# A change to a kernel

A Trainium2 kernel in raw Bass. Each change is traced through the code before it is run; then its result is given, and at the end why.

## The inputs

From the reference program:

~~~python
kernel_name = 'mk_recurrent_d2_jaxref_r8_2af2d1'
~~~

The reference program's inputs, by name, type and shape:

~~~text
L0_attn_x: float32 [8, 512, 128]
L0_attn_Wq: float32 [128, 128]
L0_attn_bq: float32 [128]
L0_attn_Wk: float32 [128, 128]
L0_attn_bk: float32 [128]
L0_attn_Wv: float32 [128, 128]
L0_attn_bv: float32 [128]
L0_attn_Wp: float32 [128, 128]
L0_attn_bp: float32 [128]
L0_ffn_gate_w: float32 [128, 8]
L0_ffn_w_gate: float32 [8, 128, 256]
L0_ffn_w_up: float32 [8, 128, 256]
L0_ffn_w_down: float32 [8, 256, 128]
L0_ffn_ws_gate: float32 [128, 256]
L0_ffn_ws_up: float32 [128, 256]
L0_ffn_ws_down: float32 [256, 128]
L1_attn_Wq: float32 [256, 128]
L1_attn_Wk: float32 [256, 128]
L1_attn_Wv: float32 [128, 128]
L1_attn_Wo: float32 [128, 128]
L1_ffn_cn_w1: float32 [128, 128]
L1_ffn_cn_b1: float32 [128]
L1_ffn_cn_w2: float32 [128, 64]
L1_ffn_cn_b2: float32 [64]
L1_ffn_cn_w3: float32 [64, 32]
L1_ffn_cn_b3: float32 [32]
L1_ffn_cn_w4: float32 [32, 1]
L1_ffn_cn_b4: float32 [1]
L1_ffn_gc_w1: float32 [128, 64]
L1_ffn_gc_b1: float32 [64]
L1_ffn_gc_w2: float32 [64, 32]
L1_ffn_gc_b2: float32 [32]
L1_ffn_gc_w3: float32 [32, 1]
L1_ffn_gc_b3: float32 [1]
L1_ffn_adaptive_range: float32 [1]
~~~

## The kernel

This version passes the check below. Parts that the changes do not touch are left out, as marked.

~~~python
from contextlib import ExitStack
import numpy as np
import concourse.bass as bass
from concourse import mybir
F32 = mybir.dt.float32
BF16 = mybir.dt.bfloat16
F32R = mybir.dt.float32r
U32 = mybir.dt.uint32
I32 = mybir.dt.int32
ALU = mybir.AluOpType
ACT = mybir.ActivationFunctionType
AX_X = mybir.AxisListType.X
P = 128
C = 128
B, T = 8, 512
# ... lines 16 to 44 left out
def wait(engine, semaphore, count):
    if isinstance(count, int) and count <= 0:
        return
    engine.wait_ge(semaphore, count)
# ... lines 49 to 84 left out
        S = {}
# ... lines 86 to 140 left out
def scale_rows(dve, S, c):
    for t in range(TT * c, TT * (c + 1)):
        last = dve.tensor_scalar(S["s"][:, t, :], S["x"][:, t, :], S["mean_var"][:, t, 0:1], S["rstd"][:, t:t + 1], ALU.subtract, ALU.mult)
# ... lines 144 to 152 left out
def attention0(nc, io, S):
    scale = DH ** -0.5
    PROBS = 12
    with ExitStack() as ctx:
# ... lines 157 to 160 left out
        full = [sb(f"full{i}", [P, T]) for i in range(2)]
        parts = [sb(f"parts{i}", [P, 2, T], F32R) for i in range(2)]
# ... lines 163 to 173 left out
        yT = full[0]
# ... lines 175 to 181 left out
        before = [sb(f"before{i}", [P, HALF + NT, E]) for i in range(2)]
# ... lines 183 to 194 left out
        signed, summed, meaned, differed = sem("signed"), sem("summed"), sem("meaned"), sem("differed")
# ... lines 196 to 202 left out
        inverted, scaled, offset = sem("inverted"), sem("scaled"), sem("offset")
# ... lines 204 to 211 left out
        filled = sem("filled")
# ... lines 213 to 268 left out
        def wait_bank(engine, n):
            if n >= 3 and units[n - 3][0:2] == ("gather", B - 1):
                wait(engine, last_read, units[n - 3][2] + 1)
            else:
                wait(engine, unit_read, n - 2)
# ... lines 274 to 278 left out
        def _(sp):
            def spread(b, op):
# ... lines 281 to 285 left out
                for n, pair in enumerate(HALVES):
                    sp.dma_start(S["spread"][b % 2][op, :, n].rearrange("r m t -> m r t"), parts[op][:, pair[op], :].bitcast(F32)).then_inc(written, 16)
# ... lines 288 to 384 left out
        def _(pool):
# ... lines 386 to 414 left out
            def split_one(b, op, done):
                f, pt = full[op], parts[op]
                wait(pool, unit_read, unit_no["qk", b, op] + 1)
                if b >= 1:
                    wait(pool, written, WRITES * b)
                pool.tensor_copy(pt[:, 0, :], f[:, :]).then_inc(high, 1)
                wait(pool, high, 2 * b + op if b else 1)
                pool.tensor_tensor(pt[:, 1, :], f[:, :], pt[:, 0, :], ALU.subtract).then_inc(done, 1)
            def binarise_rest():
# ... lines 424 to 426 left out
                pool.tensor_tensor(diff[:, two, :], sign[:, two, :], w[:, two, :], ALU.subtract).then_inc(laid_out, 1)
# ... lines 428 to 435 left out
            for i in range(2):
# ... lines 437 to 441 left out
                pool.memset(va[i][:, :, 1::2, 2 * DH + 1:2 * DH + 2], 1.0).then_inc(filled, 1)
# ... lines 443 to 447 left out
            split_one(0, 0, split_q)
            split_one(1, 0, split_q)
            split_one(1, 1, split_k)
# ... lines 451 to 478 left out
            for s in range(LAST):
# ... lines 480 to 487 left out
                if s in FIRST_QK_AT:
                    split_one(LEAD - 1, FIRST_QK_AT.index(s), (split_q, split_k)[FIRST_QK_AT.index(s)])
                if t - 1 in GATHER_AT and b >= 1:
                    scale_rows(b - 1, GATHER_AT.index(t - 1))
                for op in projected_at(b, t):
                    split_one(b + LEAD, op, (split_q, split_k)[op])
# ... lines 494 to 728 left out
        def _(act):
            def read_qk(b, op):
# ... lines 731 to 736 left out
                act.activation(full[op][:, :], bank_of(n)[:, :], ACT.Identity, bias=S["bqk"][:, op:op + 1]).then_inc(unit_read, 1)
# ... lines 738 to 831 left out
            act.wait_ge(filled, 1)
# ... lines 833 to 887 left out
        def _(dve):
# ... lines 889 to 902 left out
            def scale(c):
                dve.wait_ge(inverted, c + 1)
                for t in range(TT * c, TT * (c + 1)):
                    last = dve.tensor_scalar(x[:, t, :], x[:, t, :], mean_var[:, t, 0:1], rstd[:, t:t + 1],
                                             ALU.subtract, ALU.mult)
# ... lines 908 to 912 left out
            def binarise():
                two = slice(0, 2)
                dve.wait_ge(signed, 1)
                dve.tensor_tensor(diff[:, two, :], sign[:, two, :], w[:, two, :], ALU.subtract).then_inc(differed, 1)
                dve.wait_ge(summed, 1)
                dve.tensor_scalar(alpha[:, 4:6], alpha[:, two], 1.0 / C, None, ALU.mult).then_inc(meaned, 1)
                dve.wait_ge(differed, 1)
# ... lines 920 to 944 left out
            dve.tensor_copy(parts[1][:, 0, :], full[1][:, :]).then_inc(first_high, 1)
            dve.wait_ge(first_high, 1)
            dve.tensor_tensor(parts[1][:, 1, :], full[1][:, :], parts[1][:, 0, :], ALU.subtract).then_inc(split_k, 1)
# ... lines 948 to 959 left out
            dve.wait_ge(filled, 2)
# ... lines 961 to 996 left out
            def choose(n):
# ... lines 998 to 1000 left out
                elif n == 3:
                    dve.wait_ge(route_step, 1)
                    dve.tensor_tensor(shifted[:, :, :], prob[:, :, :], over(top), ALU.subtract).then_inc(route_step, 1)
# ... lines 1004 to 1116 left out
def moe(nc, io, S):
# ... lines 1118 to 1121 left out
    with ExitStack() as ctx:
# ... lines 1123 to 1159 left out
        EARLY = slice(0, TT * (B - 3))
# ... lines 1161 to 1269 left out
        def _(act):
# ... lines 1271 to 1293 left out
            act.activation(S["root"][:, EARLY], S["vare"][:, EARLY], ACT.Sqrt).then_inc(S["rooted"], 1)
# ... lines 1295 to 1299 left out
        def _(dve):
# ... lines 1301 to 1336 left out
            for n in range(ALL):
# ... lines 1338 to 1342 left out
                elif v in ADD_AT:
# ... lines 1344 to 1350 left out
                    if c == B - 2:
                        dve.wait_ge(measured, 2 * (B - 3))
                        dve.tensor_scalar(S["vare"][:, EARLY], S["mean_var"][:, EARLY, 1], EPS_LN, None, ALU.add).then_inc(S["rooted"], 1)
                    if 1 <= c < B - 1:
                        finish(c - 1)
                elif v == 2 * B - 2:
                    dve.wait_ge(S["rooted"], ROOTED)
                    dve.reciprocal(S["rstd"][:, EARLY], S["root"][:, EARLY]).then_inc(S["rooted"], 1)
                    finish(B - 2)
            finish(B - 1)
def second_layer(nc, io, S):
    CYCLES = 3
    D2, D3 = C // 2, C // 4
    GROUP = 4
    SLOTS = CYCLES * B // GROUP
    ALL = SLOTS * GROUP
    with ExitStack() as ctx:
# ... lines 1368 to 1371 left out
        full = [sb(f"full{i}", [P, T]) for i in range(2)]
        rest = sb("rest", [P, T])
        parts = [sb(f"parts{i}", [P, 3, T], BF16) for i in range(4)]
# ... lines 1375 to 1406 left out
        zeroed, filled = sem("zeroed"), sem("filled")
        qk_mm, qk_read, qk_cast = sem("qk_mm"), sem("qk_read"), sem("qk_cast")
        differed, split = sem("differed"), sem("split")
# ... lines 1410 to 1420 left out
        scaled, turned, stored = S["scaled"], S["turned"], S["stored"]
# ... lines 1422 to 1433 left out
        EARLY = ((0, 1), (2,), (3,), (), (4, 5), (6,), (7,))
# ... lines 1435 to 1444 left out
        def wait_now(engine, n):
            if n < B:
                wait(engine, stored, n + 1)
            else:
                wait(engine, updated[n % 2], (n - B) // 2 + 1)
        ROUNDS = 10
        QK_AT, CAST_AT, GATHER_AT, TURN_AT, PROJECT_AT, VALUES_AT = (1, 4, 7, 9), (2, 5, 8, 9), (2, 3), 5, 6, 8
        def qk_at(n):
            return (3,) + QK_AT[1:] if n == 0 else QK_AT
        def cast_at(n):
            return (4,) + CAST_AT[1:] if n == 0 else CAST_AT
        def pieces(u):
            g, r = 2 * (u // 5), u % 5
            if r < 2:
                return ((g + r, 0, 0),)
            if r < 4:
                return ((g + r - 2, 3, 0), (g + r - 2, 1, P))
            return ((g, 2, 0), (g + 1, 2, 2 * P))
        def columns(piece):
            g, kt, at = piece
            return slice(at, at + T - kt * P)
        def by_pairs(a):
            return a.rearrange("p t (c two j) s -> p (t c) two j s", two=2, j=GH)
        def by_strips(a):
            return a.rearrange("p (c s) -> p c s", s=STRIP)[:, :, 0:2 * (DH + 1)]
        @block.sync
        def _(sp):
            def stage(b, par, half, op):
                done = stack_b if half else stack_a
                wait(sp, done, STACK * (b - 1))
                wait(sp, split, 4 * b + 2 * half + op + 1)
                sp.dma_start(S["staged"][par][half, op].rearrange("s d h t -> (d h) s t"), parts[2 * half + op][:, :, :]).then_inc(staged, 16)
            def stack(b, par, half, ops=range(2)):
                done = stack_b if half else stack_a
                wait(sp, staged, 32 * (2 * b + half + 1))
                wait(sp, s_mm, 4 * ROUNDS * (b - 2) + 2 * ROUNDS * (half + 1))
                heads = slice(8 * half, 8 * half + 8)
                for op in ops:
                    for first, end in RUNS[op]:
                        part = PAIRS[first][op]
                        src = S["staged"][par][half, op, part:part + end - first].rearrange("s d h t -> (s d) h t")
                        sp.dma_start((qs, ks)[op][par][DQ1 * first:DQ1 * end, heads, :], src).then_inc(done, 16)
            def store(b):
                wait(sp, so_out, 16 * b)
                wait(sp, so_done, b + 1)
                sp.dma_start(io["out"][b].rearrange("(t p) c -> p t c", p=P), so[:, :, :]).then_inc(so_out, 16)
            def swap(n):
                t = n % B
                wait_now(sp, n)
                if n < B:
                    wait(sp, turned, n + 1)
                sp.dma_start(swapped[0:D2, t, :], now(n)[D2:C, :]).then_inc(swap_in[t], 16)
                sp.dma_start(swapped[D2:C, t, :], now(n)[0:D2, :]).then_inc(swap_in[t], 16)
            for n in range(ALL):
                if n == B:
                    stage(0, 0, 0, 0)
                    stage(0, 0, 0, 1)
                swap(n)
                if n in (B + 1, B + 2):
                    stack(0, 0, 0, (n - B - 1,))
                if n in (B + 5, B + 6):
                    stage(0, 0, 1, n - B - 5)
                if n in (B + 8, B + 9):
                    stack(0, 0, 1, (n - B - 8,))
            for half in range(2):
                stage(1, 1, half, 0)
                stage(1, 1, half, 1)
                stack(1, 1, half)
            for i in range(B):
                for half in range(2):
                    if i + 2 < B:
                        stage(i + 2, i % 2, half, 0)
                        stage(i + 2, i % 2, half, 1)
                    if i >= 1 and half == 0:
                        store(i - 1)
                    if i + 2 < B:
                        stack(i + 2, i % 2, half)
            for pair in range(2):
                wait(sp, so_out, 16 * (B - 1 + pair))
                wait(sp, so_done, B + pair)
# ... lines 1525 to 1540 stand in the diff
                wait(pool, c_mm, 2 * (b - 1))
                for t in range(3):
                    two = by_pairs(va[par])[:, 2 * t:2 * t + 2, :, :, :].rearrange("p c two j s -> p c two (j s)")
                    pool.tensor_tensor(earlier[par][:, t, :].rearrange("p (c n) -> p c n", c=2), two[:, :, 0, :], two[:, :, 1, :], ALU.add).then_inc(summed, 1)
                for t in range(1, 3):
                    wait(pool, summed, 5 * b + 2 + t)
                    pool.tensor_tensor(earlier[par][:, t, :], earlier[par][:, t, :], earlier[par][:, t - 1, :], ALU.add).then_inc(summed, 1)
            def lay_values():
                for i in range(2):
                    pool.memset(va[i][:, :, :, :].bitcast(U32), 0).then_inc(zeroed, 1)
                pool.wait_ge(zeroed, 2)
                for i in range(2):
# ... lines 1553 to 1572 stand in the diff
        def _(pe):
            def q_k(b, par, k):
                half, op = k // 2, k % 2
                w = S["wk1T"] if op else S["wq1T"]
                wait(pe, qk_read, 4 * b + k)
                to = S["misc"] if b < 2 else misc2
                pe.matmul(to[:, :], w[:, half * P:(half + 1) * P], S["xnT"][:, T * b:T * (b + 1)], start=True, stop=True).then_inc(qk_mm, 1)
            def values(b, par):
                for t in range(TT):
                    last = pe.matmul(misc[:, t * P:(t + 1) * P], S["xnT"][:, T * b + t * P:T * b + (t + 1) * P], S["wv1T"],
                                     start=True, stop=True)
                last.then_inc(v_mm, 1)
            def score(b, par, u, j):
                n = 4 * u + j
                if u == 0 and j == 0:
                    wait(pe, stack_a, STACK * (b + 1))
                if u == ROUNDS // 2 and j == 0:
                    wait(pe, stack_b, STACK * (b + 1))
                if b == 0 and u == 0:
                    wait(pe, (lay[1], lay[3], lay[3], lay[3])[j], (ALL // 2, ALL - 1, ALL - 3, ALL - 2)[j])
                wait(pe, squared, 4 * ROUNDS * b + n - 3)
                for piece in pieces(u):
                    g, kt, at = piece
                    last = pe.matmul(quad[:, n % 4, columns(piece)], ks[par][:, GH * g + j, kt * P:(kt + 1) * P],
                                     qs[par][:, GH * g + j, kt * P:T], start=True, stop=True)
                last.then_inc(s_mm, 1)
            def weigh(b, par, u):
                wait(pe, masked, ROUNDS * b + u + 1)
                if u % 5 == 0:
                    wait(pe, o_read, 2 * b + u // 5)
                if u == 0:
                    wait(pe, v_read, 2 * b + 2)
                for piece in pieces(u):
                    g, kt, at = piece
                    for j in range(GH):
                        last = pe.matmul(av[STRIP * j:STRIP * (j + 1), kt * P:T], va[par][:, kt, GH * g + j, :],
                                         probs[:, (4 * ROUNDS * b + 4 * u + j) % 12, columns(piece)], start=(u % 5 == 0),
                                         stop=(u % 5 == 4 and piece == pieces(u)[-1]), skip_group_check=True)
                last.then_inc(av_mm, 1)
            def gather(b, par, pair):
                if b == B - 1 and pair == 1:
                    wait(pe, o_read, 2 * B + 1)
                if pair == 0:
                    wait(pe, v_read, 2 * min(b + 2, B))
                    wait(pe, o_read, 2 * b + 2)
                    wait(pe, summed, 5 * b + 5)
                else:
                    wait(pe, gate_read, B)
                    wait(pe, prod_done, b)
                for k in range(2):
                    t = 2 * pair + k
                    for half in range(2):
                        at = k * WIDE + half * P
                        last = pe.matmul(gather_bank[pair][:, at:at + P], osb[par][:, half, t * P:(t + 1) * P], S["ident"], is_transpose=True,
                                         start=(k == 0 and half == 0), stop=True, skip_group_check=True)
                    if t >= 1:
                        last = pe.matmul(by_strips(gather_bank[pair][:, k * WIDE:(k + 1) * WIDE]), S["ones"], by_strips(earlier[par][:, t - 1, :]),
                                         start=False, stop=True, skip_group_check=True)
                last.then_inc(c_mm, 1)
            def turn_y(b):
                wait(pe, yn_done, 2 * b + 2)
                for t in range(TT):
                    last = pe.transpose(misc[:, t * P:(t + 1) * P], yn[:, t, :], S["ident"])
                last.then_inc(yt_mm, 1)
            def project(b):
                wait(pe, yt_read, b + 1)
                for t in range(TT):
                    last = pe.matmul(S["misc"][:, t * P:(t + 1) * P], yT[:, t * P:(t + 1) * P], S["wo1T"],
                                     start=True, stop=True)
                last.then_inc(pr_mm, 1)
            def turn_gate(t):
                pe.wait_ge(gated, t + 1)
                wait(pe, gate_read, t)
                wait(pe, qk_read, 8)
                for m in range(TT):
                    last = pe.transpose(S["misc"][:, m * P:(m + 1) * P], gate[t % 2][:, m * P:(m + 1) * P], S["ident"])
                last.then_inc(gate_mm, 1)
            def main(i, par, n):
                for u in range(ROUNDS):
                    for j in range(GH):
# ... lines 1653 to 1718 left out
            for k in range(SLOTS + 1):
                n = GROUP * k
                more = k < SLOTS
# ... lines 1722 to 1729 left out
                if not more:
                    for c in EARLY[k]:
# ... lines 1732 to 1748 left out
                if more:
# ... lines 1750 to 1752 left out
                    elif k >= 2:
                        for c in EARLY[k][:-1]:
# ... lines 1755 to 1762 left out
                if more:
                    if k >= 1:
                        for c in EARLY[k][-1:]:
# ... lines 1766 to 1793 left out
        def _(act):
            def read_qk(b, k):
                half, op = k // 2, k % 2
                wait(act, qk_mm, 4 * b + k + 1)
                wait(act, split, 4 * b + k - 1)
                act.activation(full[op][:, :], (S["misc"] if b < 2 else misc2)[:, :], ACT.Copy).then_inc(qk_read, 1)
# ... lines 1800 to 1823 left out
            def main(i, par, n):
                for u in range(ROUNDS):
                    squares(i, u)
                    if n == 0 and u == 1:
                        for c in EARLY[SLOTS]:
# ... lines 1829 to 1867 left out
            for k in range(SLOTS + 1):
                n = GROUP * k
                more = k < SLOTS
                if more:
                    layer1(n)
                if k == 0:
                    store_tile(act, S, 1)
                    store_tile(act, S, 2)
                    read_qk(0, 0)
                if k == 1:
                    store_tile(act, S, 6)
                if k >= 1:
                    layer3(k - 1)
                if more:
                    layer1(n + 1)
                if k == 0:
                    store_tile(act, S, 3)
                if k == 1:
                    store_tile(act, S, 7)
                if k >= 1:
                    layer4(n - GROUP)
                    layer4(n - GROUP + 1)
                if k == 1:
                    context_net(0)
                if more:
                    layer2(2 * k)
                    if k == 1:
                        context_net(1)
                    elif k >= 2:
                        for c in EARLY[k][:-1]:
                            read_qk(c // 4, c % 4)
                    layer1(n + 2)
                    if k == 1:
                        context_net(2)
                    if k == 0:
                        store_tile(act, S, 4)
                        read_qk(0, 1)
                    layer1(n + 3)
                if k >= 1:
                    layer4(n - GROUP + 2)
                    layer4(n - GROUP + 3)
                if more:
                    layer2(2 * k + 1)
                    if k >= 1:
                        for c in EARLY[k][-1:]:
                            read_qk(c // 4, c % 4)
                if k == 0:
                    store_tile(act, S, 5)
            for i in range(B):
                main(i, i % 2, i)
            def read_last(pair):
                two = slice(2 * P * pair, 2 * P * (pair + 1))
                wait(act, av_mm, ROUNDS * B - 1 + pair)
                wait(act, c_mm, 2 * (B - 2))
                act.activation(osb[1][:, 1, two], av[:, two], ACT.Copy).then_inc(o_read, 1)
            def read_yT_last(pair):
                two = slice(2 * P * pair, 2 * P * (pair + 1))
                wait(act, yt_mm, B + pair)
                wait(act, pr_mm, B - 1)
                act.activation(yT[:, two], bank[pair][:, two], ACT.Copy).then_inc(yt_read, 1)
            read_last(0)
            read_last(1)
            read_yT_last(0)
            read_yT_last(1)
        @block.vector
        def _(dve):
            def cast(b, k):
                half, op = k // 2, k % 2
                wait(dve, qk_read, 4 * b + k + 1)
                wait(dve, staged, 32 * (2 * b + half - 1))
                dve.tensor_copy(parts[k][:, 0, :], full[op][:, :]).then_inc(qk_cast, 1)
            def mask(b, u):
                at = 4 * ((ROUNDS * b + u) % 3)
                wait(dve, squared, 4 * ROUNDS * b + 4 * u + 4)
                if u % 5 < 2:
                    blocks, triangles = probs[:, at:at + 4, 0:P], S["tri"][:, None, :].broadcast_to([P, GH, P])
                elif u % 5 < 4:
                    blocks, triangles = probs[:, at:at + 4, 0:2 * P], S["two_tri"][:, None, :].broadcast_to([P, GH, 2 * P])
                else:
                    blocks = probs[:, at:at + 4, :].rearrange("p j (m q) -> p (j m) q", q=P)[:, 0::2, :]
                    triangles = S["tri"][:, None, :].broadcast_to([P, 2 * GH, P])
                dve.scalar_tensor_tensor(out=blocks, in0=blocks, scalar=1.0, in1=triangles, op0=ALU.add, op1=ALU.mult).then_inc(masked, 1)
            def read_v_heads(b, par):
                wait(dve, v_mm, b + 1)
                wait(dve, av_mm, ROUNDS * (b - 1))
                wait(dve, summed, 5 * (b - 1))
                got = misc[:, :].rearrange("p (t two j d) -> p t two j d", two=2, j=GH, d=DH)
                dve.tensor_copy(by_pairs(va[par])[:, :, 0, :, 0:DH], got[:, :, 0, :, :]).then_inc(v_read, 1)
                dve.tensor_copy(by_pairs(va[par])[:, :, 1, :, DH + 1:2 * DH + 1], got[:, :, 1, :, :]).then_inc(v_read, 1)
            def divide(b, pair):
                c = 2 * b + pair + 1
                wait(dve, c_mm, c)
                m = gather_bank[pair][:, :].rearrange("p (c j s) -> p c j s", j=GH, s=STRIP)
                dve.tensor_scalar(den[:, :, :, :], m[:, :, :, DH:2 * DH + 2:DH + 1], 2 * EPS_L1, None, ALU.add).then_inc(floored, 1)
                wait(dve, floored, c)
                dve.reciprocal(rden[:, :, :, :], den[:, :, :, :]).then_inc(rec, 1)
                wait(dve, rec, c)
                if pair == 0:
                    wait(dve, so_done, b)
                rows = yn[:, 2 * pair:2 * pair + 2, :].rearrange("p k (c two j d) -> p (k c) two j d", two=2, j=GH, d=DH)
                for two in range(2):
                    last = dve.tensor_tensor(rows[:, :, two, :, :], m[:, :, :, (DH + 1) * two:(DH + 1) * two + DH],
                                             rden[:, :, :, two, None].broadcast_to([P, 2 * H // 8, GH, DH]), ALU.mult)
                last.then_inc(yn_done, 1)
            def result(b):
                wait(dve, pr_mm, b + 1)
                dve.tensor_tensor(prod[:, :, :], S["misc"][:, :].rearrange("p (t c) -> p t c", t=TT), S["s"][:, TT * b:TT * (b + 1), :], ALU.mult).then_inc(prod_done, 1)
                wait(dve, prod_done, b + 1)
                wait(dve, so_out, 16 * b)
                dve.tensor_tensor(so[:, :, :], prod[:, :, :], S["x"][:, TT * b:TT * (b + 1), :], ALU.add).then_inc(so_done, 1)
            def main(i, par, n):
                for u in range(ROUNDS):
                    if n >= 1 or u >= 1:
                        mask(i, u)
                    if n == 0 and u == 1:
                        for c in LAST:
                            cast(c // 4, c % 4)
                    if n == 0 and u >= 2:
                        read_gate(u - 2)
                    if n <= 5 and u in cast_at(n):
                        cast(i + 2, cast_at(n).index(u))
                    if u in GATHER_AT and n >= 1:
                        divide(i - 1, GATHER_AT.index(u))
                    if u == PROJECT_AT and n >= 1:
                        result(i - 1)
                    if u == VALUES_AT and n <= 6:
                        read_v_heads(i + 1, 1 - par)
            def read_gate(t):
                dve.wait_ge(gate_mm, t + 1)
                dve.tensor_copy(S["s"][:, TT * t:TT * (t + 1), :], S["misc"][:, :].rearrange("p (m c) -> p m c", m=TT)).then_inc(gate_read, 1)
            def refine():
                wait(dve, S["rooted"], VARIED)
                dve.tensor_scalar(rstd[:, LATE].bitcast(I32), S["vare"][:, LATE].bitcast(I32), -0.5, MAGIC, ALU.mult, ALU.add).then_inc(S["rooted"], 1)
                dve.tensor_scalar(S["root"][:, LATE], S["vare"][:, LATE], -0.5, None, ALU.mult).then_inc(S["rooted"], 1)
                for k in range(NEWTON):
                    at = VARIED + 2 + 3 * k
                    dve.wait_ge(S["rooted"], at)
                    dve.tensor_tensor(S["step"][:, LATE], rstd[:, LATE], rstd[:, LATE], ALU.mult).then_inc(S["rooted"], 1)
                    dve.wait_ge(S["rooted"], at + 1)
                    dve.tensor_tensor(S["step"][:, LATE], S["step"][:, LATE], S["root"][:, LATE], ALU.mult).then_inc(S["rooted"], 1)
                    dve.wait_ge(S["rooted"], at + 2)
                    dve.scalar_tensor_tensor(out=rstd[:, LATE], in0=S["step"][:, LATE], scalar=1.5, in1=rstd[:, LATE],
                                             op0=ALU.add, op1=ALU.mult).then_inc(S["rooted"], 1)
            for c in (1, 2, 3):
                scale_rows(dve, S, c)
            for t in range(LATE.start, NT):
                last = dve.bn_stats(out=S["stats"][:, t, :], in_=S["x"][:, t, :])
            last.then_inc(g_vec, 1)
            dve.wait_ge(g_vec, MEASURED)
            for t in range(LATE.start, NT):
                last = dve.bn_aggr(out=mean_var[:, t, :], in_=S["stats"][:, t, :])
            last.then_inc(g_vec, 1)
            dve.wait_ge(g_vec, JOINED)
            dve.tensor_scalar(S["vare"][:, LATE], mean_var[:, LATE, 1], EPS_LN, None, ALU.add).then_inc(S["rooted"], 1)
            scale_rows(dve, S, 4)
            refine()
# ... lines 2024 to 2031 stand in the diff
            dve.tensor_scalar(half[:, 2:3], bias[:, AR:AR + 1], 0.3, S["sign"], ALU.mult, ALU.mult)
            dve.tensor_scalar(half[:, 3:4], bias[:, AR:AR + 1], 0.7, S["sign"], ALU.mult, ALU.mult)
            dve.tensor_scalar(half[:, 4:5], S["sign"], 0.1, None, ALU.mult).then_inc(g_vec, 1)
            wait(dve, stored, B)
            dve.tensor_scalar(context[:, :], S["means"][:, :], 1.0 / T, None, ALU.mult).then_inc(g_vec, 1)
            dve.wait_ge(g_vec, HALVED)
            dve.tensor_scalar(half[:, 5:6], half[:, 2:3], half[:, 2:3], TINY * TINY, ALU.mult, ALU.is_lt).then_inc(g_vec, 1)
            dve.wait_ge(g_vec, SMALL)
            dve.tensor_scalar(half[:, 6:7], half[:, 5:6], 2 * TINY, half[:, 2:3], ALU.mult, ALU.add).then_inc(g_vec, 1)
            dve.wait_ge(g_vec, RANGE)
            dve.reciprocal(half[:, 7:8], half[:, 6:7]).then_inc(g_vec, 1)
            dve.wait_ge(g_act, 3)
            dve.tensor_scalar(base[:, :], gt[:, :], half[:, 3:4], half[:, 4:5], ALU.mult, ALU.add).then_inc(g_vec, 1)
            dve.wait_ge(g_vec, BASE)
            dve.tensor_scalar(base[:, :], base[:, :], half[:, 7:8], None, ALU.mult).then_inc(g_vec, 1)
            dve.wait_ge(g_vec, RATIO)
            def product(n):
                t = n % B
                wait(dve, lay[3], n + 1)
                dve.wait_ge(swap_in[t], 32 * (n // B + 1))
                wait(dve, updated[n % 2], n // 2)
                dve.scalar_tensor_tensor(out=delta[n % 2], in0=twist[n % GROUP], scalar=base[:, t:t + 1], in1=swapped[:, t, :],
                                         op0=ALU.add, op1=ALU.mult).then_inc(delta_done, 1)
            def update(n):
                wait(dve, delta_done, n + 1)
                t = n % B
                dve.scalar_tensor_tensor(out=out[t // GROUP][:, t % GROUP, :], in0=delta[n % 2], scalar=half[:, 6:7], in1=now(n),
                                         op0=ALU.mult, op1=ALU.add).then_inc(updated[n % 2], 1)
            for n in range(0, ALL, 2):
                if n == ALL - GROUP:
                    read_v_heads(0, 0)
                if n == ALL - 2:
                    mask(0, 0)
                product(n)
                product(n + 1)
                update(n)
                update(n + 1)
# ... lines 2069 to 2074 stand in the diff
                two, at = slice(2 * pair, 2 * pair + 2), slice(TT * (B - 1) + 2 * pair, TT * (B - 1) + 2 * pair + 2)
                wait(dve, pr_mm, B + pair)
                dve.tensor_tensor(prod[:, two, :], quad[:, pair, 0:2 * P].rearrange("p (t c) -> p t c", t=2), S["s"][:, at, :], ALU.mult)\
                   .then_inc(prod_done, 1)
                wait(dve, prod_done, B + pair)
                wait(dve, so_out, 16 * (B - 1))
                dve.tensor_tensor(so[:, two, :], prod[:, two, :], S["x"][:, at, :], ALU.add).then_inc(so_done, 1)
            divide(B - 1, 0)
            divide(B - 1, 1)
            result_last(0)
            result_last(1)
_INS = ["L0_attn_x", "L0_attn_Wq", "L0_attn_bq", "L0_attn_Wk", "L0_attn_bk", "L0_attn_Wv", "L0_attn_bv", "L0_attn_Wp",
        "L0_attn_bp", "L0_ffn_gate_w", "L0_ffn_w_gate", "L0_ffn_w_up", "L0_ffn_w_down", "L0_ffn_ws_gate",
        "L0_ffn_ws_up", "L0_ffn_ws_down", "L1_attn_Wq", "L1_attn_Wk", "L1_attn_Wv", "L1_attn_Wo", "L1_ffn_cn_w1",
        "L1_ffn_cn_b1", "L1_ffn_cn_w2", "L1_ffn_cn_b2", "L1_ffn_cn_w3", "L1_ffn_cn_b3", "L1_ffn_cn_w4",
        "L1_ffn_cn_b4", "L1_ffn_gc_w1", "L1_ffn_gc_b1", "L1_ffn_gc_w2", "L1_ffn_gc_b2", "L1_ffn_gc_w3",
        "L1_ffn_gc_b3", "L1_ffn_adaptive_range"]
def kernel(**inputs):
    import concourse.bacc as bacc
    from concourse.bass_utils import run_bass_kernel_spmd
    nc = bacc.Bacc("TRN2", target_bir_lowering=False, num_devices=1)
    arrays = {f"in_{name}": np.ascontiguousarray(inputs[name]) for name in _INS}
    arrays["in_shape_constants"] = shape_constants()
    io = {}
    for name, a in arrays.items():
        io[name[3:]] = nc.dram_tensor(name, a.shape, mybir.dt.from_np(a.dtype), kind="ExternalInput").ap()
    io["out"] = nc.dram_tensor("out_0", (B, T, C), F32, kind="ExternalOutput").ap()
    build_program(nc, io)
    r = run_bass_kernel_spmd(nc, [arrays], core_ids=[0])
    return r.results[0]["out_0"]
~~~

## The check

Each version is built for the chip and then run in the instruction-level simulator with its race detector on. The run must end, and the outputs must be finite and agree with the reference within bounds. A version can fail by a data race, a semaphore race, a deadlock, NaN or inf, wrong values, a read of memory that it has not written, or a refusal by the build. The simulator fills memory that was never written with NaN and refuses most reads of bytes that still belong to an earlier tile.

## Change 1, to the kernel above

~~~diff
--- before.py
+++ after.py
@@ -1525,16 +1525,16 @@
                 two = slice(2 * pair, 2 * pair + 2)
                 sp.dma_start(io["out"][B - 1].rearrange("(t p) c -> p t c", p=P)[:, two, :], so[:, two, :]).then_inc(so_out, 16)
             sp.wait_ge(so_out, 16 * (B + 1))
+        def split_one(engine, c):
+            f, r, pt = full[c % 2], rest, parts[c % 4]
+            wait(engine, qk_cast, c + 1)
+            wait(engine, split, c)
+            engine.tensor_tensor(r[:, :], f[:, :], pt[:, 0, :], ALU.subtract).then_inc(differed, 1)
+            engine.tensor_tensor(pt[:, 1, :], f[:, :], pt[:, 0, :], ALU.subtract).then_inc(differed, 1)
+            wait(engine, differed, 2 * c + 2)
+            engine.tensor_tensor(pt[:, 2, :], r[:, :], pt[:, 1, :], ALU.subtract).then_inc(split, 1)
         @block.gpsimd
         def _(pool):
-            def split_one(c, k):
-                f, r, pt = full[k % 2], rest, parts[k]
-                wait(pool, qk_cast, c + 1)
-                wait(pool, split, c)
-                pool.tensor_tensor(r[:, :], f[:, :], pt[:, 0, :], ALU.subtract).then_inc(differed, 1)
-                pool.tensor_tensor(pt[:, 1, :], f[:, :], pt[:, 0, :], ALU.subtract).then_inc(differed, 1)
-                wait(pool, differed, 2 * c + 2)
-                pool.tensor_tensor(pt[:, 2, :], r[:, :], pt[:, 1, :], ALU.subtract).then_inc(split, 1)
             def sum_earlier(b, par):
                 wait(pool, v_read, 2 * b + 2)
                 pool.wait_ge(gated, B)
@@ -1553,20 +1553,15 @@
                     pool.memset(by_pairs(va[i])[:, :, 0, :, DH:DH + 1], 1.0)
                     pool.memset(by_pairs(va[i])[:, :, 1, :, 2 * DH + 1:2 * DH + 2], 1.0).then_inc(filled, 1)
             pool.wait_ge(scaled, B)
-            for k in range(SLOTS + 1):
-                if k == 4:
-                    lay_values()
-                for i in range(2):
-                    for c in EARLY[k][i:i + 1] if k < SLOTS - 1 else ():
-                        split_one(c, c % 4)
+            lay_values()
             for c in LAST:
-                split_one(c, c % 4)
+                split_one(pool, c)
             for b in range(2, B):
-                split_one(4 * b, 0)
-                split_one(4 * b + 1, 1)
+                split_one(pool, 4 * b)
+                split_one(pool, 4 * b + 1)
                 sum_earlier(b - 2, b % 2)
-                split_one(4 * b + 2, 2)
-                split_one(4 * b + 3, 3)
+                split_one(pool, 4 * b + 2)
+                split_one(pool, 4 * b + 3)
             sum_earlier(B - 2, 0)
             sum_earlier(B - 1, 1)
         @block.tensor
@@ -2024,8 +2019,9 @@
             dve.wait_ge(S["rooted"], VARIED + 2 + 3 * NEWTON)
             for c in range(5, B):
                 scale_rows(dve, S, c)
-            cast(0, 0)
-            cast(0, 1)
+            for c in range(2):
+                cast(0, c)
+                split_one(dve, c)
             dve.wait_ge(S["net_in"], S["net_loads"])
             dve.tensor_scalar(half[:, 0:1], bias[:, B4:B4 + 1], 0.5, None, ALU.mult)
             dve.tensor_scalar(half[:, 1:2], bias[:, G3:G3 + 1], 0.5, None, ALU.mult)
@@ -2069,6 +2065,7 @@
                 early, i = EARLY[n // GROUP + 1], n // 2 % 2
                 for c in early[i:i + 1] if n < ALL - 2 * GROUP else ():
                     cast(c // 4, c % 4)
+                    split_one(dve, c)
             for i in range(B):
                 main(i, i % 2, i)
             def result_last(pair):
~~~

### Trace

**Step 1. The hunks in order.**
- Hunk 1 (line 1525): `split_one(engine, c)` becomes a shared function over `full[c % 2]`, `rest` and `parts[c % 4]`, with semaphores `qk_cast`, `split` and `differed`. The Pool copy is removed.
- Hunk 2 (line 1553): the Pool `for k in range(SLOTS + 1)` loop goes. `lay_values()` now follows `pool.wait_ge(scaled, B)` directly. Pool splits only `LAST` and b ≥ 2.
- Hunk 3 (line 2024): DVE runs `cast(0, c)` and then `split_one(dve, c)` for c = 0, 1.
- Hunk 4 (line 2069): `split_one(dve, c)` follows each early `cast`.

**Step 2. Are the same pieces split, in the same order?** SLOTS = 3·8/4 = 6 and ALL = 24. The old Pool loop took `EARLY[k]` for k < 5, which is c = 0, 1, 2, 3, 4, 5. On DVE, hunk 3 gives 0 and 1. Hunk 4 reads `EARLY[n // 4 + 1]` while n < 16: n=0 gives 2, n=4 gives 3, n=8 and 10 give none, n=12 gives 4, n=14 gives 5. `LAST` is defined out of sight, but DVE casts it and Pool splits it as before. The sequence is complete.

**Step 3. Indices.** The old call `split_one(4*b + 2, 2)` used `full[0]` and `parts[2]`. The new c = 4b+2 gives c % 2 = 0 and c % 4 = 2. The buffers are identical.

**Step 4. Can DVE block itself?** For c=0, `cast` raises `qk_cast` to 1, and the split waits for 1. `wait(engine, split, 0)` returns at once. The two subtracts raise `differed` to 2, and the wait is 2·0+2 = 2. The third raises `split` to 1. For c=5 the values are `qk_cast` 6, `split` 5, `differed` 12. Every value comes from earlier DVE instructions, so the split adds no foreign dependency. `cast(1, 0)` at n=12 still waits `staged` ≥ 32, met by the two stage DMAs that SP issues at n=8 after `split` 1 and 2. No cycle appears.

**Step 5. Do two engines mix increments on `split` or `differed`?** Pool's next piece, c=6, waits `split` ≥ 6, which only the six DVE splits can supply. `differed` is then 12, and Pool raises it to 14 for its own wait of 14. The handover is ordered, so no value has two possible sources.

**Step 6. Reuse of `rest`, `full` and `parts`.** `rest` is rewritten after `wait(engine, split, c)`, which covers its previous reader, including across the handover at c=6. ACT's `read_qk` for c waits `split` ≥ c−1, so the split of c−2, the last reader of `full[c % 2]`, has ended. For c=4, `parts[0]` planes 1 and 2 are written after the cast's own `staged` wait on the same queue. SP reads after `split` ≥ c+1. The reads of `pt[:, 0, :]` and `pt[:, 1, :]` are preceded by `qk_cast` and `differed` waits, which matters because the Trainium skill's VectorE page says DRAIN does not make a same-engine read-after-write safe.

**Step 7. Operands.** These are two-input subtracts in SBUF on all 128 partitions, fp32 and bf16 in, fp32 or bf16 out. Both inputs start at partition 0, so the different-quadrant hang does not apply. The fp32 remainder `rest` is kept, so the values match the Pool version.

**Step 8. What did the removed Pool block order?** Formerly Pool issued splits 0–3, then `lay_values`, then splits 4 and 5. A wait for `split` ≥ 5 therefore lay behind the memsets of `va`. One printed consumer is ACT's read of c=6, `wait(act, split, 4 * b + k - 1)` = 5, at k=5. PE's `q_k` for c=7 waits `qk_read` ≥ 7, so PE inherited that link too. Now `split` 5 is DVE's own work and carries nothing from Pool.

**Step 9. Who touches `va` next?** DVE does, in `read_v_heads(0, 0)` at n = ALL − 4 = 20: `dve.tensor_copy(by_pairs(va[par])[:, :, 0, :, 0:DH], ...)`. This overwrites bytes that `pool.memset(va[i][:, :, :, :].bitcast(U32), 0)` zeroed, a write-after-write between two engines. Its waits are `v_mm` ≥ 1, while `av_mm` −10 and `summed` −5 return at once. Does DVE wait on `zeroed` or `filled`? No printed DVE line does. `values` on PE, which raises `v_mm`, has no wait at all in its body.

**Step 10. Is there another Pool link before n=20?** After `lay_values`, Pool's next increments come from `LAST`, whose cast is in `main` at n=0, u=1, after this loop. `summed` comes later still. The only remaining signal is `filled`, raised at the end of the memsets. No printed wait in `second_layer` names it; the waits `act.wait_ge(filled, 1)` and `dve.wait_ge(filled, 2)` belong to `attention0`'s own semaphore. PE and ACT lines around the `values` call are left out, so a wait there cannot be excluded.

**Step 11. Does the earlier placement of the memsets save it?** They follow `scaled` ≥ 8 by program order and would normally end long before n=20. That is timing and not order: Pool and DVE are independent queues, and the skill's overview says that they synchronize only through semaphores. DVE has no printed path to the memsets' completion. `weigh` reaches `va` through `v_read`, which comes from the same DVE copies, so its reads of the ones and zero columns have the same gap.

**Step 12. Weighing.** The moved arithmetic, counts, reuse and handover are sound. The weak place is `lay_values`: splits 4 and 5 on Pool carried its completion onward through `split`, and that path is gone. On the printed lines, nothing now orders the Pool memset of `va[0]` with the DVE copy at n=20. The forecast is a data race on `va`; the doubt is a possible `filled` wait among the omitted PE lines.

Verdict before the run: it fails with a data race (chance of passing: 38 in 100).

### Result

The version failed with a data race.

~~~text
RaceCondition: Single-core race (core 0)
WRITE(a1_va0) without proper synchronization with prior op WRITE(a1_va0) which is Pool instruction #255, but this WRITE is only synchronized with Pool instructions through #254.
Prior Instruction I-9627 :  PL Memset wait:S[scaled]>=8 out=[dt.uint32@a1_va0_set:[[2048, 128], [1, 2048]]] mode=Const constant=0  update:S[a1_zeroed]++1
Current Instruction I-13401 : DVE TensorCopy wait:S[a1_v_mm]>=1 out=[dt.float32@a1_va0_set:[[2048, 128], [256, 8], [32, 4], [1, 8]]] in=[dt.float32@bank0_set:[[512, 128], [64, 8], [1, 32]]]  update:S[a1_v_read]++1
~~~

## Trying a fix

Steps 8 to 11 found it: Pool memset #255 (I-9627) zeroes a1_va0, and the DVE copy I-13401 of `read_v_heads(0, 0)` waits only for `a1_v_mm` ≥ 1, which reaches #254. DVE must wait for `filled` 2, covering the ones and `va[1]` too.

~~~diff
--- before.py
+++ after.py
@@ -2056,4 +2056,5 @@
             for n in range(0, ALL, 2):
                 if n == ALL - GROUP:
+                    dve.wait_ge(filled, 2)
                     read_v_heads(0, 0)
                 if n == ALL - 2:
~~~

`filled` reaches 2 after both zero memsets and all four memsets of ones, so both buffers are laid before any DVE copy. PE and the later Pool sums inherit this through `v_read`. Pool needs only `scaled` ≥ 8, so no cycle appears. The remaining risks are a left-out use of `filled` and a second lost order from the moved splits; both look small. Chance of passing: 90 in 100.

The patched version passed the check.

The pass confirms that the added DVE wait orders the copies into `va` after Pool's memsets; the patched version was not run on a chip. It cures the fault and keeps the splits on DVE. It asks slightly early for `va[1]`, where `filled` 1 would do for `va[0]`; a wait inside `read_v_heads` would separate them. "Pool needs only `scaled` ≥ 8" omits `pool.wait_ge(zeroed, 2)`, which Pool's own memsets meet.

## Why change 1 failed

Before the change, ACT's wait for `split` ≥ 5 lay behind `lay_values()` on Pool, and the link likely reached DVE through PE; the place of the `values` call is left out.

The deciding rule is the Trainium skill's architecture overview: engines synchronize only through semaphores, and unsynced access to one memory is a hazard. On hardware a late memset could overwrite values that DVE has copied into `va[0]`.

The trace in hindsight. Steps 8 and 9 decided it, and they hold. Step 10 is loose where it calls `filled` the only remaining signal: the zeroing memsets also raise `zeroed`, but the only printed wait for it in `second_layer` is Pool's own. Steps 10 and 12 left open a `filled` wait among the omitted PE and ACT lines; the result shows that no omitted line orders this pair. Step 11's same gap for the ones columns is not named by the message; the `filled` wait in the patched version covers it.

To carry over. When work moves from one engine's queue to another, list what its semaphore increments implied about unrelated earlier instructions on the old queue, such as buffer initialisation, and find the wait that still orders each of them with its next writer or reader.
